# A change to a kernel

A Trainium2 kernel in Tile for eight cores. Each change is traced through the code before it is run; then its result is given, and at the end why.

## The inputs

From the reference program:

~~~python
kernel_name = 'mk_xattn_ffn_d2_seqx_r8_1f18a5'
~~~

The reference program's inputs, by name, type and shape, before any split over the cores:

~~~text
x: bfloat16 [8, 128, 128]
ctx_768: bfloat16 [8, 128, 96]
L0_xattn_Wq: bfloat16 [128, 128]
L0_xattn_bq: bfloat16 [128]
L0_xattn_Wkv: bfloat16 [256, 96]
L0_xattn_bkv: bfloat16 [256]
L0_xattn_Wo: bfloat16 [128, 128]
L0_xattn_bo: bfloat16 [128]
L0_ffn_router_w: bfloat16 [8, 128]
L0_ffn_expert_fc: bfloat16 [8, 128, 512]
L0_ffn_expert_proj: bfloat16 [8, 128, 512]
L1_xattn_Wq: bfloat16 [128, 128]
L1_xattn_bq: bfloat16 [128]
L1_xattn_Wk: bfloat16 [96, 128]
L1_xattn_bk: bfloat16 [128]
L1_xattn_Wv: bfloat16 [96, 128]
L1_xattn_bv: bfloat16 [128]
L1_xattn_Wo: bfloat16 [128, 128]
L1_xattn_bo: bfloat16 [128]
L1_ffn_Wg: bfloat16 [128, 8]
L1_ffn_bg: bfloat16 [8]
L1_ffn_W1: bfloat16 [8, 128, 256]
L1_ffn_b1: bfloat16 [8, 256]
L1_ffn_W2: bfloat16 [8, 256, 128]
L1_ffn_b2: bfloat16 [8, 128]
~~~

## The kernel

This version passes the check below.

~~~python
import math
import concourse.tile as tile
from concourse import bass, mybir
BF = mybir.dt.bfloat16
F32 = mybir.dt.float32
U32 = mybir.dt.uint32
I32 = mybir.dt.int32
ALU = mybir.AluOpType
ACT = mybir.ActivationFunctionType
AX = mybir.AxisListType
ENG = mybir.EngineType
SCALE = 1.0 / math.sqrt(8.0)
CLAMP = 10000.0
THRESH = 4224
Z_MIN, Z_MAX = 1e-20, 1e25
def input_shard_spec():
    b = ("core_a", "core_b", "hbm")
    return {"x": (b, None, None), "ctx_768": (b, None, None)}
def kernel(tc, ins, outs):
    nc = tc.nc
    out = outs[0]
    pe, dve, act, pool = nc.tensor, nc.vector, nc.scalar, nc.gpsimd
    mm = pe.matmul
    with (
        tc.sbuf_pool(name="sb", bufs=1) as sb,
        tc.sbuf_pool(name="wk", bufs=2) as wk,
        tc.psum_pool(name="pbig", bufs=4) as pbig,
        tc.psum_pool(name="psm", bufs=2) as psm,
        tc.psum_pool(name="pacc", bufs=2) as pacc,
        tc.manual_schedule(engines={ENG.PE, ENG.DVE, ENG.Activation, ENG.Pool, ENG.SP}),
    ):
        def T(shape, dt, name):
            return sb.tile(shape, dt, name=name)
        def small(shape, dt, name):
            return psm.tile(shape, dt, name=name, tag="small")
        def bank(shape, name):
            return pbig.tile(shape, F32, name=name, tag="big")
        ident = T([128, 128], BF, "ident")
        ones = T([128, 512], BF, "ones")
        eps = T([128, 1], F32, "eps")
        iota8 = T([128, 8], F32, "iota8")
        v1 = [T([128, 16, 9], BF, f"v1_{i}") for i in range(2)]
        wkp = [T([97, 4, 136], BF, f"wkp{i}") for i in range(2)]
        bkv = T([97, 256], BF, "bkv")
        wv0 = T([97, 16, 8], BF, "wv0")
        ctxT = T([97, 128], BF, "ctxT")
        e8 = T([128, 8, 128], BF, "e8")
        xs = T([128, 128], BF, "xs")
        ctx = T([128, 96], BF, "ctx")
        wkv = T([128, 2, 96], BF, "wkv")
        wq0 = T([128, 128], BF, "wq0")
        wo0 = T([128, 128], BF, "wo0")
        rw = T([8, 128], BF, "rw")
        fc = T([128, 8, 512], BF, "fc")
        proj = T([128, 8, 512], BF, "proj")
        wq1 = T([128, 128], BF, "wq1")
        wk1 = T([97, 128], BF, "wk1")
        wv1 = T([97, 128], BF, "wv1")
        wo1 = T([128, 128], BF, "wo1")
        wg = T([128, 8], BF, "wg")
        w1 = T([128, 8, 256], BF, "w1")
        w2 = T([128, 8, 2, 128], BF, "w2")
        b1 = T([128, 256], BF, "b1")
        row = T([128, 520], BF, "row")
        ROW = {}
        off = 0
        for n, w in (("L0_xattn_bq", 128), ("L0_xattn_bo", 128),
                     ("L1_xattn_bq", 128), ("L1_xattn_bo", 128), ("L1_ffn_bg", 8)):
            ROW[n] = row[:, off:off + w]
            off += w
        def ldrow(n, dst=None):
            src = ins[n][:] if len(ins[n].shape) == 1 else ins[n][:].flatten()
            nc.sync.dma_start(out=ROW[n][0:1] if dst is None else dst, in_=src.unsqueeze(0))
        dve.memset(ones[:, 0:128], 1.0)
        dve.memset(row[:], 0.0)
        nc.sync.dma_start(out=xs[:], in_=ins["x"][0])
        pool.memset(ident[:], 1.0)
        pool.affine_select(out=ident[:], in_=ident[:], compare_op=ALU.is_equal, fill=0.0, base=0,
                           pattern=[[-1, 128]], channel_multiplier=1)
        pool.memset(b1[:], 0.0)
        b2 = T([128, 128], BF, "b2")
        pool.memset(b2[:], 0.0)
        mask4 = T([128, 4], BF, "mask4")
        pool.memset(mask4[:], 0.0)
        for p in range(4):
            pool.memset(mask4[32 * p:32 * p + 32, p:p + 1], 1.0)
        act.dma_start(out=ctx[:], in_=ins["ctx_768"][0])
        nc.sync.dma_start(out=wkv[:], in_=ins["L0_xattn_Wkv"].rearrange("(a p) c -> p a c", p=128))
        nc.sync.dma_start(out=wq0[:], in_=ins["L0_xattn_Wq"][:, :])
        ldrow("L0_xattn_bkv", bkv[96:97, :])
        act.preload_act_table_set("natural_log_exp_and_others")
        ldrow("L0_xattn_bq")
        nc.sync.dma_start(out=wo0[:], in_=ins["L0_xattn_Wo"][:, :])
        ldrow("L0_xattn_bo")
        nc.sync.dma_start(out=rw[:], in_=ins["L0_ffn_router_w"][:, :])
        nc.sync.dma_start(out=wk1[0:96, :], in_=ins["L1_xattn_Wk"][:, :])
        ldrow("L1_xattn_bk", wk1[96:97, :])
        nc.sync.dma_start(out=wv1[0:96, :], in_=ins["L1_xattn_Wv"][:, :])
        ldrow("L1_xattn_bv", wv1[96:97, :])
        nc.sync.dma_start(out=wq1[:], in_=ins["L1_xattn_Wq"][:, :])
        ldrow("L1_xattn_bq")
        ldrow("L1_xattn_bo")
        nc.sync.dma_start(out=wo1[:], in_=ins["L1_xattn_Wo"][:, :])
        nc.sync.dma_start(out=wg[:], in_=ins["L1_ffn_Wg"][:, :])
        ldrow("L1_ffn_bg")
        nc.sync.dma_start(out=b1[0:8, :], in_=ins["L1_ffn_b1"][:, :])
        nc.sync.dma_start(out=b2[0:8, :], in_=ins["L1_ffn_b2"][:, :])
        dve.memset(eps[:], 1e-5)
        dve.memset(wkp[0][:], 0.0)
        dve.memset(ctxT[96:97, :], 1.0)
        for i in range(2):
            dve.memset(v1[i][:, :, 8:9], 1.0)
        center = T([128, 128], BF, "center")
        dve.tensor_scalar(out=center[:], in0=ident[:], scalar1=-1.0 / 128, scalar2=None, op0=ALU.add)
        pool.memset(wkp[1][:], 0.0)
        pool.memset(ones[:, 128:512], 1.0)
        for e in range(0, 8, 2):
            pool.dma_start(out=proj[:, e:e + 2], in_=ins["L0_ffn_expert_proj"][e:e + 2].rearrange("e d h -> d e h"))
        for e in range(0, 8, 2):
            pool.dma_start(out=fc[:, e:e + 2], in_=ins["L0_ffn_expert_fc"][e:e + 2].rearrange("e d h -> d e h"))
        def lhs_pad(t, v):
            f = t.rearrange("c v k -> c (v k)")
            return f[:, 128 * v:128 * v + 128]
        fast = [True]
        spare = [None]
        def warm(n):
            if fast[0] and n > 0:
                if spare[0] is None:
                    spare[0] = pacc.tile([128, 512], F32, name="acc", tag="acc")
                for _ in range(n):
                    mm(spare[0][:, 0:128], lhsT=ones[:, 0:128], rhs=ones[:, 0:128], start=True, stop=True)
        def take():
            t = spare[0]
            spare[0] = None
            return pacc.tile([128, 512], F32, name="acc", tag="acc") if t is None else t
        def transpose_ps(src, rows, cols, name="tp"):
            ps = small([cols, rows], BF, name)
            pe.transpose(ps[:], src, ident[:rows, :rows])
            return ps
        def copy(eng, out_, in_):
            if eng is act:
                act.copy(out=out_, in_=in_)
            else:
                eng.tensor_copy(out=out_, in_=in_)
        def transpose(src, rows, cols, name, eng=dve):
            ps = transpose_ps(src, rows, cols)
            dst = T([cols, rows], BF, name)
            copy(eng, dst[:], ps[:])
            return dst
        def moments(src):
            st = wk.tile([128, 6], F32, name="st", tag="st")
            dve.bn_stats(out=st[:], in_=src)
            mv = wk.tile([128, 2], F32, name="mv", tag="mv")
            dve.bn_aggr(out=mv[:], in_=st[:])
            return mv
        def log_var(mv):
            lg = wk.tile([128, 1], F32, name="lg", tag="lg")
            act.activation(lg[:], mv[:, 1:2], ACT.Ln, bias=eps[:])
            return lg
        def power(lg, exponent):
            rs = wk.tile([128, 1], F32, name="rs", tag="rs")
            act.activation(rs[:], lg[:], ACT.Exp, scale=exponent)
            return rs
        def stats(src):
            mv = moments(src)
            return mv, power(log_var(mv), -0.5)
        def normal(src, mv, rs, name):
            xn = T([128, 128], BF, "xn" + name)
            dve.tensor_scalar(out=xn[:], in0=src, scalar1=mv[:, 0:1], scalar2=rs[:], op0=ALU.subtract, op1=ALU.mult)
            return xn
        def normalize(src, mv, rs, name):
            return transpose(normal(src, mv, rs, name)[:], 128, 128, "xT" + name)
        def keys(i):
            kps = bank([128, 4, 128], "kps")
            for v in range(4):
                mm(kps[:, v], lhsT=lhs_pad(wkp[i][:], v), rhs=ctxT[:], start=True, stop=True)
            k = T([128, 4, 128], BF, f"kexp{i}")
            act.copy(out=k[:].rearrange("r v m -> r (v m)"), in_=kps[:].rearrange("r v m -> r (v m)"))
            return k
        def values(i, w, eng, pl=None):
            vps = pl.tile([128, 16, 8], F32, name="vps", tag="big") if pl else small([128, 16, 8], F32, "vps")
            mm(vps[:], lhsT=ctxT[:], rhs=w, start=True, stop=True)
            copy(eng, v1[i][:, :, 0:8], vps[:])
        def query_bias(bq):
            qps = small([128, 128], F32, "qps")
            mm(qps[:], lhsT=bq, rhs=ones[:, 0:128], start=True, stop=False)
            return qps
        warm(21)
        mv, rs = stats(xs[:])
        copy(dve, ctxT[0:96, :], transpose_ps(ctx[:], 128, 96)[:])
        warm(3)
        ps = pbig.tile([96, 2, 128], BF, name="tp2", tag="big")
        for a in range(2):
            pe.transpose(ps[:, a], wkv[:, a], ident[:])
        wkvh = ps[:].rearrange("c a (h k j) -> c (a h) k j", h=8, k=2)
        bkvh = bkv[96:97, :].rearrange("o (h k j) -> o h k j", h=16, k=2)
        def pad_dst(t):
            return t.rearrange("c v (q k) -> c v q k", k=8)[:, :, 0:16:4, :]
        act.copy(out=pad_dst(wkp[0][0:96]), in_=wkvh[:, :, 0, :].rearrange("c (p v) j -> c v p j", v=4))
        act.copy(out=wv0[0:96], in_=wkvh[:, :, 1, :])
        xn = normal(xs[:], mv, rs, "0")
        dve.tensor_copy(out=pad_dst(wkp[0][96:97]), in_=bkvh[:, :, 0, :].rearrange("o (p v) j -> o v p j", v=4))
        warm(1)
        wq0T = transpose(wq0[:], 128, 128, "wq0T")
        warm(1)
        xT = transpose(xn[:], 128, 128, "xT0")
        dve.tensor_copy(out=wv0[96:97], in_=bkvh[:, :, 1, :])
        kexp0 = keys(0)
        qps = query_bias(ROW["L0_xattn_bq"])
        projT = T([128, 8, 4, 128], BF, "projT")
        def proj_task(e, eng, big=False):
            t = []
            def f():
                t.append(pbig.tile([128, 4, 128], BF, name="tppb", tag="big") if big else small([128, 4, 128], BF, "tpp"))
                for c in range(4):
                    pe.transpose(t[0][:, c], proj[:, e, c * 128:(c + 1) * 128], ident[:])
            def g():
                copy(eng, projT[:, e].rearrange("h c d -> h (c d)"), t[0][:].rearrange("h c d -> h (c d)"))
            return f, g
        recs = T([128, 2, 16], F32, "recs")
        m80 = T([128, 8], F32, "m80")
        m8 = T([128, 8], F32, "m81")
        def query(qps, xT, wqT):
            mm(qps[:], lhsT=wqT, rhs=xT[:], start=False, stop=True)
            q = wk.tile([128, 128], BF, name="q", tag="q")
            dve.tensor_copy(out=q[:], in_=qps[:])
            return q
        def mix(O, rec):
            dve.reciprocal(out=rec, in_=O[:, :, 8])
            On = wk.tile([128, 16, 8], BF, name="On", tag="On")
            dve.tensor_tensor(out=On[:], in0=O[:, :, 0:8], in1=rec.unsqueeze(2).to_broadcast([128, 16, 8]), op=ALU.mult)
            return On
        def attention(i, q, kexp, v, hook, fill, SB=None, xT=None):
            O = take()[:, 0:144].rearrange("q (h j) -> q h j", j=9)
            S = []
            for p in range(4):
                if SB:
                    S.append(SB[p] if p < 2 else bias_s(p))
                    for j in range(4):
                        mm(S[p][:, j], lhsT=fold[:, p, j], rhs=xT[:], start=False, stop=j == 3, skip_group_check=True)
                    continue
                S.append(bank([128, 4, 128], "S"))
                r = slice(32 * p, 32 * p + 32)
                for j in range(4):
                    mm(S[p][:, j], lhsT=kexp[r, j, :], rhs=q[r, :], start=True, stop=True)
            PT = []
            for p in range(4):
                pt = wk.tile([128, 512], BF, name="PT", tag="PT", bufs=4)
                act.activation(pt[:], S[p][:].rearrange("k v q -> k (v q)"), ACT.Exp, scale=SCALE)
                PT.append(pt)
            for p in range(4):
                if p < 3 or i:
                    hook(p)
                warm(fill[p])
                av(O, PT[p], v, p)
            if not i:
                hook(3)
            return mix(O, recs[:, i])
        def attention_max(q, kexp, v, clamp):
            O = take()[:, 0:144].rearrange("q (h j) -> q h j", j=9)
            for p in range(4):
                S = bank([128, 4, 128], "S")
                r = slice(32 * p, 32 * p + 32)
                for j in range(4):
                    mm(S[:, j], lhsT=q[r, :], rhs=kexp[r, j, :], start=True, stop=True)
                sc = wk.tile([128, 4, 128], F32, name="sc", tag="sc")
                dve.tensor_scalar(out=sc[:], in0=S[:], scalar1=SCALE, scalar2=None, op0=ALU.mult)
                if clamp:
                    dve.tensor_scalar(out=sc[:], in0=sc[:], scalar1=clamp, scalar2=-clamp, op0=ALU.min, op1=ALU.max)
                mx = wk.tile([128, 4], F32, name="mx", tag="mx")
                dve.tensor_reduce(out=mx[:], in_=sc[:], axis=AX.X, op=ALU.max)
                dve.tensor_tensor(out=sc[:], in0=sc[:], in1=mx[:].unsqueeze(2).to_broadcast([128, 4, 128]), op=ALU.subtract)
                P = wk.tile([128, 4, 128], BF, name="P", tag="P")
                act.activation(P[:].rearrange("q v k -> q (v k)"), sc[:].rearrange("q v k -> q (v k)"), ACT.Exp)
                ps = small([128, 4, 128], BF, "tpp")
                for j in range(4):
                    pe.transpose(ps[:, j], P[:, j], ident[:])
                pt = wk.tile([128, 512], BF, name="PT", tag="PT", bufs=4)
                dve.tensor_copy(out=pt[:], in_=ps[:].rearrange("k v q -> k (v q)"))
                av(O, pt, v, p)
            rec = wk.tile([128, 16], F32, name="rec", tag="rec")
            return mix(O, rec[:])
        def av(O, pt, v, p):
            for i in range(4):
                mm(O[:, 4 * p + i, :], lhsT=pt[:, i * 128:(i + 1) * 128], rhs=v[:, 4 * p + i, :], start=True, stop=True)
        def out0_start():
            x1 = take()[:, 0:128]
            mm(x1, lhsT=ident[:], rhs=xs[:], start=True, stop=False)
            mm(x1, lhsT=ones[:, 0:128], rhs=ROW["L0_xattn_bo"], start=False, stop=False)
            xc = small([128, 128], F32, "xc")
            mm(xc[:], lhsT=center[:], rhs=xsT, start=True, stop=False)
            mm(xc[:], lhsT=boc[:], rhs=ones[:, 0:128], start=False, stop=False)
            return x1, xc
        def out0_end(On, x1, xc, after0, after1):
            oT = transpose(On[:].rearrange("q h j -> q (h j)"), 128, 128, "oT0")
            after0()
            mm(xc[:], lhsT=woc, rhs=oT[:], start=False, stop=True)
            mm(x1, lhsT=oT[:], rhs=wo0T, start=False, stop=True)
            after1()
            xT = T([128, 128], BF, "xT1")
            dve.tensor_copy(out=xT[:], in_=xc[:])
            return xT, x1
        def ffn0(xT, x1, tail=()):
            i80 = T([128, 8], U32, "i80")
            i80f = T([128, 1], F32, "i80f")
            oh = T([128, 8], BF, "oh")
            ohs = T([128, 4], F32, "ohs")
            xe = T([128, 4, 128], BF, "xe")
            def up0(e):
                h = bank([128, 4, 128], "h")
                for c in range(4):
                    mm(h[:, c], lhsT=fc[:, e, c * 128:(c + 1) * 128], rhs=xT[:] if e < 4 else xe[:, e - 4], start=True, stop=True)
                return h
            lps = small([128, 8], F32, "lps")
            mm(lps[:], lhsT=xT[:], rhs=rwT, start=True, stop=True)
            hs = {e: up0(e) for e in range(3)}
            st = wk.tile([128, 6], F32, name="st", tag="st")
            dve.bn_stats(out=st[:], in_=x1)
            dve.max(out=m80[:], in_=lps[:])
            mv = wk.tile([128, 2], F32, name="mv", tag="mv")
            dve.bn_aggr(out=mv[:], in_=st[:])
            if fast[0]:
                dve.tensor_scalar(out=oh[:], in0=lps[:], scalar1=m80[:, 0:1], scalar2=None, op0=ALU.is_ge)
            else:
                dve.max_index(out=i80[:], in_max=m80[:], in_values=lps[:])
                dve.tensor_copy(out=i80f[:], in_=i80[:, 0:1])
                dve.tensor_scalar(out=oh[:], in0=iota8[:], scalar1=i80f[:], scalar2=None, op0=ALU.is_equal)
            x1c = wk.tile([128, 128], F32, name="nacc", tag="xacc", bufs=4)
            dve.tensor_copy(out=x1c[:], in_=x1)
            mk = small([128, 4, 128], F32, "mask")
            for e in range(4):
                mm(mk[:, e], lhsT=oh[:, e + 4:e + 5].to_broadcast([128, 128]), rhs=ident[:], start=True, stop=True)
            hs[3] = up0(3)
            sq = {}
            rl = {}
            o2 = {}
            def relu0(e, eng=act):
                r = wk.tile([128, 512], BF, name="r", tag="r", bufs=6)
                h = hs[e][:].rearrange("h c t -> h (c t)")
                if eng is act:
                    act.activation(r[:], h, ACT.Relu)
                else:
                    eng.tensor_scalar(out=r[:], in0=h, scalar1=0.0, scalar2=None, op0=ALU.max)
                rl[e] = r
            def sq0(e, eng):
                s = wk.tile([128, 512], BF, name="s", tag="s", bufs=6)
                if eng is act:
                    act.activation(s[:], rl[e][:], ACT.Square)
                else:
                    eng.tensor_tensor(out=s[:], in0=rl[e][:], in1=rl[e][:], op=ALU.mult)
                sq[e] = s
            om = []
            def down0(e):
                if e < 4:
                    o2[e] = take() if e == 3 else small([128, 128], F32, "o2s")
                elif not om:
                    om.append(take())
                o = o2[e][:, 0:128] if e < 4 else om[0][:, 0:128]
                for c in range(4):
                    mm(o, lhsT=sq[e][:, c * 128:(c + 1) * 128], rhs=projT[:, e, c],
                       start=c == 0 and e <= 4, stop=c == 3 and (e < 4 or e == 7))
            acc = [x1c[:]]
            def comb0(e):
                n = wk.tile([128, 128], F32, name="nacc", tag="xacc", bufs=4)
                o, g = (o2[e][:, 0:128], ohs[:, e:e + 1]) if e < 4 else (om[0][:, 0:128], rs2[:])
                dve.scalar_tensor_tensor(out=n[:], in0=o, scalar=g, in1=acc[0], op0=ALU.mult, op1=ALU.add)
                acc[0] = n[:]
            def mask0(a):
                dve.tensor_tensor(out=xe[:, a:a + 2], in0=mk[:, a:a + 2], in1=xT[:].unsqueeze(1).to_broadcast([128, 2, 128]), op=ALU.mult)
            relu0(0)
            lg = log_var(mv)
            relu0(1, dve)
            sq0(0, pool)
            relu0(2)
            rs2 = power(lg, -1.0)
            sq0(1, pool)
            mask0(0)
            mask0(2)
            relu0(3)
            dve.tensor_scalar(out=ohs[:], in0=oh[:, 0:4], scalar1=rs2[:], scalar2=None, op0=ALU.mult)
            hs[4] = up0(4)
            sq0(2, dve)
            relu0(4)
            hs[5] = up0(5)
            down0(0)
            hs[6] = up0(6)
            relu0(5)
            sq0(3, dve)
            comb0(0)
            sq0(4, dve)
            down0(2)
            hs[7] = up0(7)
            relu0(6)
            comb0(2)
            down0(3)
            relu0(7)
            sq0(7, act)
            sq0(5, dve)
            down0(1)
            comb0(3)
            down0(4)
            sq0(6, dve)
            down0(5)
            comb0(1)
            if tail:
                tail[0]()
            down0(6)
            down0(7)
            if tail:
                tail[1]()
            comb0(7)
            return acc[0]
        mine = T([128, 128], BF, "mine")
        def bias1(k):
            h = bank([128, 2, 2, 128], "h1")
            for c in range(2):
                mm(h[:, c], lhsT=b1[:, c::2], rhs=e8[:, 2 * k:2 * k + 2, :], start=c == 0, stop=False, skip_group_check=True)
            return h
        def ffn1(On, x2h, x2l, hb, check=None):
            y = take()[:, 0:128]
            if check:
                check[0]()
            mm(y, lhsT=ones[:, 0:128], rhs=ROW["L1_xattn_bo"], start=True, stop=False)
            mm(y, lhsT=ident[:], rhs=x2h[:], start=False, stop=False)
            mm(y, lhsT=ident[:], rhs=x2l[:], start=False, stop=False)
            hb.append(bias1(2))
            o2 = []
            def bias2(e, n, o):
                o = o[:, 0:128 * n]
                for j in range(n):
                    mm(o[:, 128 * j:128 * j + 128], lhsT=e8[:, e + j], rhs=b2[:], start=j == 0, stop=False, skip_group_check=True)
                o2.extend(o[:, 128 * j:128 * j + 128] for j in range(n))
            oT = transpose(On[:].rearrange("q h j -> q (h j)"), 128, 128, "oT1")
            warm(2)
            hb.append(bias1(3))
            mm(y, lhsT=oT[:], rhs=wo1[:], start=False, stop=True)
            mv = moments(y)
            rs = power(log_var(mv), -0.5)
            x3 = T([128, 128], F32, "x3")
            dve.tensor_copy(out=x3[:], in_=y)
            act.preload_act_table(ACT.Gelu)
            if check:
                check[1]()
            lps = small([128, 8], F32, "lps")
            mm(lps[:], lhsT=ones[:, 0:128], rhs=bgp[0][:], start=True, stop=False)
            mm(lps[:], lhsT=ones[:, 0:128], rhs=bgp[1][:], start=False, stop=False)
            warm(18)
            if check:
                check[2]()
            xT = normalize(x3[:], mv, rs, "3")
            b01 = take()
            b23 = take()
            bias2(0, 1, b01)
            lpa = b01[:, 128:136]
            mm(lpa, lhsT=ones[:, 0:128], rhs=bgp[0][:], start=False, stop=False, skip_group_check=True)
            mm(lpa, lhsT=ones[:, 0:128], rhs=bgp[1][:], start=False, stop=False, skip_group_check=True)
            def up1(k):
                for j in range(2):
                    for c in range(2):
                        mm(hb[k][:, c, j], lhsT=w1[:, 2 * k + j, c::2], rhs=xT[:], start=False, stop=c == 1 and j == 1, skip_group_check=True)
            mm(lps[:], lhsT=xT[:], rhs=wgp[0][:], start=False, stop=False)
            mm(lps[:], lhsT=xT[:], rhs=wgp[1][:], start=False, stop=True)
            mm(lpa, lhsT=xT[:], rhs=wgp[0][:], start=False, stop=False, skip_group_check=True)
            mm(lpa, lhsT=xT[:], rhs=wgp[1][:], start=False, stop=True, skip_group_check=True)
            up1(0)
            bias2(1, 1, small([128, 128], F32, "o2s"))
            up1(1)
            bias2(2, 2, b23)
            up1(2)
            i8 = T([128, 8], U32, "i81")
            i8f = T([128, 2], F32, "i8f")
            th = T([128, 8], F32, "th")
            mk = T([128, 8], F32, "mk")
            mk2 = T([128, 8], F32, "mk2")
            rt = T([128, 8], F32, "rt")
            ge = T([128, 8], F32, "ge")
            zz = T([128, 1], F32, "zz")
            sm = T([128, 1], F32, "sm")
            dn = T([128, 1], F32, "dn")
            gl = {}
            def gelu(k, j=None):
                if k not in gl:
                    gl[k] = wk.tile([128, 2, 2, 128], BF, name="gl", tag="gl", bufs=4)
                if j is None:
                    act.activation(gl[k][:].rearrange("h a b t -> h (a b t)"), hb[k][:].rearrange("h a b t -> h (a b t)"), ACT.Gelu)
                else:
                    act.activation(gl[k][:, :, j], hb[k][:, :, j], ACT.Gelu)
            dve.max(out=m8[:], in_=lps[:])
            dve.max_index(out=i8[:], in_max=m8[:], in_values=lps[:])
            act.activation(th[:], lpa, ACT.Tanh, scale=-1.0, bias=m8[:, 0:1])
            gelu(0, 0)
            gelu(0, 1)
            dve.tensor_copy(out=i8f[:], in_=i8[:, 0:2])
            dve.tensor_scalar(out=th[:], in0=th[:], scalar1=1.0, scalar2=None, op0=ALU.add)
            dve.tensor_scalar(out=mk[:], in0=iota8[:], scalar1=i8f[:, 0:1], scalar2=None, op0=ALU.is_equal)
            dve.reciprocal(out=rt[:], in_=th[:])
            dve.scalar_tensor_tensor(out=mk2[:], in0=iota8[:], scalar=i8f[:, 1:2], in1=mk[:], op0=ALU.is_equal, op1=ALU.add)
            dve.scalar_tensor_tensor(out=ge[:], in0=rt[:], scalar=0.5, in1=mk2[:], op0=ALU.subtract, op1=ALU.mult, accum_out=sm[:])
            r4 = T([128, 4], F32, "r4")
            pool.tensor_tensor(out=r4[:], in0=rt[:, 0:4], in1=rt[:, 4:8], op=ALU.add)
            pool.tensor_tensor(out=r4[:, 0:2], in0=r4[:, 0:2], in1=r4[:, 2:4], op=ALU.add)
            pool.tensor_tensor(out=zz[:], in0=r4[:, 0:1], in1=r4[:, 1:2], op=ALU.add)
            pool.tensor_scalar(out=zz[:], in0=zz[:], scalar1=1e-9, scalar2=-4e-9, op0=ALU.mult, op1=ALU.add)
            pool.tensor_tensor(out=zz[:], in0=zz[:], in1=sm[:], op=ALU.add)
            acc_ = {}
            def down1(e):
                for c in range(2):
                    mm(o2[e], lhsT=gl[e // 2][:, c, e % 2], rhs=w2[:, e, c], start=False, stop=c == 1, skip_group_check=True)
            def comb1(e):
                n = wk.tile([128, 128], F32, name="nacc", tag=f"yacc{e % 2}", bufs=2)
                if e > 1:
                    dve.scalar_tensor_tensor(out=n[:], in0=o2[e], scalar=ge[:, e:e + 1], in1=acc_[e % 2][:], op0=ALU.mult, op1=ALU.add)
                else:
                    dve.tensor_scalar(out=n[:], in0=o2[e], scalar1=ge[:, e:e + 1], scalar2=None, op0=ALU.mult)
                acc_[e % 2] = n
            down1(0)
            bias2(4, 2, bank([128, 512], "o2b"))
            down1(1)
            up1(3)
            comb1(0)
            comb1(1)
            gelu(1)
            down1(2)
            down1(3)
            bias2(6, 2, bank([128, 512], "o2b"))
            comb1(2)
            comb1(3)
            dve.reciprocal(out=dn[:], in_=zz[:])
            for k in (2, 3):
                gelu(k)
                down1(2 * k)
                down1(2 * k + 1)
                comb1(2 * k)
                comb1(2 * k + 1)
            xa = T([128, 128], F32, "xa")
            dve.scalar_tensor_tensor(out=xa[:], in0=acc_[0][:], scalar=dn[:], in1=x3[:], op0=ALU.mult, op1=ALU.add)
            dve.scalar_tensor_tensor(out=mine[:], in0=acc_[1][:], scalar=dn[:], in1=xa[:], op0=ALU.mult, op1=ALU.add)
        def split(x):
            hi = T([128, 128], BF, "hi")
            lo = T([128, 128], BF, "lo")
            pool.tensor_copy(out=hi[:], in_=x)
            pool.tensor_tensor(out=lo[:], in0=x, in1=hi[:], op=ALU.subtract)
            return hi, lo
        pt = [proj_task(e, act if e in (3, 5, 6, 7) else dve, e > 2) for e in range(8)]
        boc = T([128, 128], BF, "boc")
        bs = T([128, 1], F32, "bs")
        pool.iota(iota8[:], pattern=[[1, 8]], base=0, channel_multiplier=0, allow_small_or_imprecise_dtypes=True)
        pool.tensor_copy(out=pad_dst(wkp[1][:]), in_=wk1[:].rearrange("c (p v j) -> c v p j", p=4, v=4))
        prep = T([128, 392], BF, "prep")
        wo0T, woc, xsT, rwT = prep[:, 0:128], prep[:, 128:256], prep[:, 256:384], prep[:, 384:392]
        wgp = [T([128, 8], BF, f"wgp{i}") for i in range(2)]
        bgp = [T([128, 8], BF, f"bgp{i}") for i in range(2)]
        for w, parts, n in ((wg[:], wgp, "w"), (ROW["L1_ffn_bg"], bgp, "b")):
            f = T([128, 8], F32, "tenth" + n)
            pool.tensor_scalar(out=f[:], in0=w, scalar1=0.1, scalar2=None, op0=ALU.mult)
            pool.tensor_copy(out=parts[0][:], in_=f[:])
            pool.tensor_tensor(out=parts[1][:], in0=f[:], in1=parts[0][:], op=ALU.subtract)
        q = query(qps, xT, wq0T[:])
        dve.tensor_reduce(out=bs[:], in_=ROW["L0_xattn_bo"], axis=AX.X, op=ALU.add)
        dve.tensor_scalar(out=bs[:], in0=bs[:], scalar1=-1.0 / 128, scalar2=None, op0=ALU.mult)
        dve.tensor_scalar(out=boc[:], in0=ROW["L0_xattn_bo"], scalar1=bs[:], scalar2=None, op0=ALU.add)
        values(0, wv0[:].rearrange("c h j -> c (h j)"), act)
        def hook0(p):
            if p == 0:
                pt[0][0]()
                pt[0][1]()
                ps = small([128, 392], F32, "prep")
                mm(ps[:, 256:384], lhsT=xs[:], rhs=ident[:], start=True, stop=True)
                mm(ps[:, 0:128], lhsT=wo0[:], rhs=ident[:], start=True, stop=True)
                mm(ps[:, 128:256], lhsT=wo0[:], rhs=center[:], start=True, stop=True)
                mm(ps[:, 384:392], lhsT=rw[:], rhs=ident[0:8, 0:8], start=True, stop=True)
                dve.tensor_copy(out=prep[:], in_=ps[:])
            elif p < 3:
                pt[p][0]()
                pt[p][1]()
            else:
                pt[3][0]()
                pt[4][0]()
        wqb = T([128, 128], BF, "wqb")
        bqm = T([128, 4], BF, "bqm")
        fold = T([128, 4, 4, 128], BF, "fold")
        fps = {}
        def fold_mm(p):
            fps[p] = bank([128, 4, 128], "fold")
            r = slice(32 * p, 32 * p + 32)
            mm(fps[p][:], lhsT=wqb[r, :], rhs=kv1[0][r], start=True, stop=True)
        def fold_copy(p):
            act.copy(out=fold[:, p], in_=fps[p][:])
        def bias_s(p):
            S = bank([128, 4, 128], "S")
            for j in range(4):
                mm(S[:, j], lhsT=kexp1[:, j, :], rhs=bqm[:, p:p + 1].to_broadcast([128, 128]), start=j == 0, stop=False, skip_group_check=True)
            return S
        On = attention(0, q, kexp0, v1[0], hook0, (2, 1, 1, 0))
        pt[3][1]()
        pt[4][1]()
        pt[5][0]()
        pt[5][1]()
        x1, xc = out0_start()
        def after0():
            wps = bank([128, 129], "wqb")
            mm(wps[:, 0:128], lhsT=wq1[:], rhs=ident[:], start=True, stop=True)
            mm(wps[:, 128:129], lhsT=ROW["L1_xattn_bq"], rhs=ones[:, 0:1], start=True, stop=True)
            dve.tensor_copy(out=wqb[:], in_=wps[:, 0:128])
            dve.tensor_scalar(out=bqm[:], in0=mask4[:], scalar1=wps[:, 128:129], scalar2=None, op0=ALU.mult)
            pt[6][0]()
            pt[6][1]()
        def after1():
            pt[7][0]()
            pt[7][1]()
        xT, x1 = out0_end(On, x1, xc, after0, after1)
        kv1 = []
        def tail0():
            kv1.append(keys(1))
        def tail1():
            for p in range(4):
                fold_mm(p)
            fold_copy(0)
        x2 = ffn0(xT, x1, (tail0, tail1))
        kexp1 = kv1[0]
        pool.dma_start(out=w1[:], in_=ins["L1_ffn_W1"].rearrange("e d h -> d e h"))
        x2h, x2l = split(x2)
        pool.tensor_copy(out=e8[:], in_=ident[:, 0:8].unsqueeze(2).to_broadcast([128, 8, 128]))
        pool.dma_start(out=w2[:], in_=ins["L1_ffn_W2"].rearrange("e (h c) d -> h e c d", c=2))
        mv = moments(x2)
        lg = log_var(mv)
        values(1, wv1[:], dve)
        rs = power(lg, -0.5)
        for p in (1, 2, 3):
            fold_copy(p)
        warm(13)
        SB = [bias_s(0)]
        warm(4)
        xT = normalize(x2, mv, rs, "2")
        SB.append(bias_s(1))
        hb = []
        def hook1(p):
            if p in (1, 2):
                hb.append(bias1(p - 1))
        On = attention(1, None, kexp1, v1[1], hook1, (0, 0, 0, 0), SB, xT)
        okc = T([128, 1], I32, "okc")
        below = T([128, 32], F32, "below")
        above = T([128, 32], F32, "above")
        good = T([128, 33], BF, "good")
        okp = []
        def check_rows():
            r = recs[:].rearrange("q l h -> q (l h)")
            pool.tensor_scalar(out=below[:], in0=r, scalar1=1.0 / Z_MIN, scalar2=None, op0=ALU.is_lt)
            pool.tensor_scalar(out=above[:], in0=r, scalar1=1.0 / Z_MAX, scalar2=None, op0=ALU.is_gt)
            pool.tensor_tensor(out=good[:, 0:32], in0=above[:], in1=below[:], op=ALU.mult)
            pool.tensor_scalar(out=good[:, 32:33], in0=m80[:, 0:1], scalar1=m80[:, 1:2], scalar2=None, op0=ALU.is_gt)
        def check_sum():
            okp.append(small([1, 33], F32, "okp"))
            mm(okp[0][:], lhsT=ones[:, 0:1], rhs=good[:], start=True, stop=True)
        def check_count():
            with nc.allow_low_precision("a count up to 4224"):
                dve.tensor_reduce(out=okc[0:1, :], in_=okp[0][:], axis=AX.X, op=ALU.add)
        ffn1(On, x2h, x2l, hb, check=(check_rows, check_sum, check_count))
        nok = nc.values_load(okc[0:1, 0:1], engines=[ENG.PE, ENG.DVE, ENG.Activation, ENG.Pool, ENG.SP], min_val=0, max_val=4224)
        with tc.If(nok < THRESH, preferred_fallthrough_block=False):
            fast[0] = False
            act.preload_act_table_set("natural_log_exp_and_others")
            mv, rs = stats(xs[:])
            xT = normalize(xs[:], mv, rs, "s0")
            On = attention_max(query(query_bias(ROW["L0_xattn_bq"]), xT, wq0T[:]), kexp0, v1[0], None)
            x1, xc = out0_start()
            xT, x1 = out0_end(On, x1, xc, lambda: None, lambda: None)
            x2 = ffn0(xT, x1)
            mv, rs = stats(x2)
            x2h, x2l = split(x2)
            xT = normalize(x2, mv, rs, "s2")
            On = attention_max(query(query_bias(ROW["L1_xattn_bq"]), xT, wq1[:]), kexp1, v1[1], CLAMP)
            ffn1(On, x2h, x2l, [bias1(0), bias1(1)])
        half = [T([32, 8, 2, 128], BF, f"every{h}") for h in range(2)]
        with tc.collective(replica_groups=[list(range(8))], shared_outs=half, sems=2) as cc:
            for h in range(2):
                cc.remote_dma_broadcast_einops(half[h], mine[64 * h:64 * h + 64, :], remote_sem=cc.sems[h],
                                               repeat="R (p two) f -> S p R two f", sizes={"two": 2})
            for h in range(2):
                cc.wait_inc(cc.sems[h], 16, acquire=[half[h]])
        for h in range(2):
            nc.sync.dma_start(out=out[:, 64 * h:64 * h + 64, :].rearrange("b (p two) d -> p b (two d)", two=2),
                              in_=half[h].rearrange("p b two d -> p b (two d)"))
~~~

## The check

Each version is built for the chip and then run in the instruction-level simulator with its race detector on. The run must end, and the outputs must be finite and agree with the reference within bounds. A version can fail by a data race, a semaphore race, a deadlock, NaN or inf, wrong values, a read of memory that it has not written, or a refusal by the build. The simulator fills memory that was never written with NaN and refuses most reads of bytes that still belong to an earlier tile. Tile gives a tile its slot at its first write; tiles of one tag take their slots in the order in which the code first writes them, while other ready work may be reordered; a deadlock over slots is found when the kernel is built.

## Change 1, to the kernel above

~~~diff
--- before.py
+++ after.py
@@ -316,6 +316,8 @@
             hs = {e: up0(e) for e in range(3)}
             st = wk.tile([128, 6], F32, name="st", tag="st")
             dve.bn_stats(out=st[:], in_=x1)
+            if tail:
+                tail[2]()
             dve.max(out=m80[:], in_=lps[:])
             mv = wk.tile([128, 2], F32, name="mv", tag="mv")
             dve.bn_aggr(out=mv[:], in_=st[:])
@@ -541,7 +543,7 @@
             pool.tensor_copy(out=hi[:], in_=x)
             pool.tensor_tensor(out=lo[:], in0=x, in1=hi[:], op=ALU.subtract)
             return hi, lo
-        pt = [proj_task(e, act if e in (3, 5, 6, 7) else dve, e > 2) for e in range(8)]
+        pt = [proj_task(e, act if e in (4, 6, 7) else dve, e > 2) for e in range(8)]
         boc = T([128, 128], BF, "boc")
         bs = T([128, 1], F32, "bs")
         pool.iota(iota8[:], pattern=[[1, 8]], base=0, channel_multiplier=0, allow_small_or_imprecise_dtypes=True)
@@ -550,16 +552,18 @@
         wo0T, woc, xsT, rwT = prep[:, 0:128], prep[:, 128:256], prep[:, 256:384], prep[:, 384:392]
         wgp = [T([128, 8], BF, f"wgp{i}") for i in range(2)]
         bgp = [T([128, 8], BF, f"bgp{i}") for i in range(2)]
-        for w, parts, n in ((wg[:], wgp, "w"), (ROW["L1_ffn_bg"], bgp, "b")):
-            f = T([128, 8], F32, "tenth" + n)
-            pool.tensor_scalar(out=f[:], in0=w, scalar1=0.1, scalar2=None, op0=ALU.mult)
-            pool.tensor_copy(out=parts[0][:], in_=f[:])
-            pool.tensor_tensor(out=parts[1][:], in0=f[:], in1=parts[0][:], op=ALU.subtract)
+        def tenths():
+            for w, parts, n in ((wg[:], wgp, "w"), (ROW["L1_ffn_bg"], bgp, "b")):
+                f = T([128, 8], F32, "tenth" + n)
+                pool.tensor_scalar(out=f[:], in0=w, scalar1=0.1, scalar2=None, op0=ALU.mult)
+                pool.tensor_copy(out=parts[0][:], in_=f[:])
+                pool.tensor_tensor(out=parts[1][:], in0=f[:], in1=parts[0][:], op=ALU.subtract)
         q = query(qps, xT, wq0T[:])
         dve.tensor_reduce(out=bs[:], in_=ROW["L0_xattn_bo"], axis=AX.X, op=ALU.add)
         dve.tensor_scalar(out=bs[:], in0=bs[:], scalar1=-1.0 / 128, scalar2=None, op0=ALU.mult)
         dve.tensor_scalar(out=boc[:], in0=ROW["L0_xattn_bo"], scalar1=bs[:], scalar2=None, op0=ALU.add)
         values(0, wv0[:].rearrange("c h j -> c (h j)"), act)
+        start0 = []
         def hook0(p):
             if p == 0:
                 pt[0][0]()
@@ -573,17 +577,19 @@
             elif p < 3:
                 pt[p][0]()
                 pt[p][1]()
+                if p == 2:
+                    start0.extend(out0_start())
             else:
-                pt[3][0]()
-                pt[4][0]()
-        wqb = T([128, 128], BF, "wqb")
+                for e in (3, 4, 5):
+                    pt[e][0]()
+        wqb = T([128, 129], BF, "wqb")
         bqm = T([128, 4], BF, "bqm")
         fold = T([128, 4, 4, 128], BF, "fold")
         fps = {}
         def fold_mm(p):
             fps[p] = bank([128, 4, 128], "fold")
             r = slice(32 * p, 32 * p + 32)
-            mm(fps[p][:], lhsT=wqb[r, :], rhs=kv1[0][r], start=True, stop=True)
+            mm(fps[p][:], lhsT=wqb[r, 0:128], rhs=kv1[0][r], start=True, stop=True)
         def fold_copy(p):
             act.copy(out=fold[:, p], in_=fps[p][:])
         def bias_s(p):
@@ -594,21 +600,18 @@
         On = attention(0, q, kexp0, v1[0], hook0, (2, 1, 1, 0))
         pt[3][1]()
         pt[4][1]()
-        pt[5][0]()
-        pt[5][1]()
-        x1, xc = out0_start()
+        wps = []
         def after0():
-            wps = bank([128, 129], "wqb")
-            mm(wps[:, 0:128], lhsT=wq1[:], rhs=ident[:], start=True, stop=True)
-            mm(wps[:, 128:129], lhsT=ROW["L1_xattn_bq"], rhs=ones[:, 0:1], start=True, stop=True)
-            dve.tensor_copy(out=wqb[:], in_=wps[:, 0:128])
-            dve.tensor_scalar(out=bqm[:], in0=mask4[:], scalar1=wps[:, 128:129], scalar2=None, op0=ALU.mult)
+            wps.append(take())
+            mm(wps[0][:, 0:128], lhsT=wq1[:], rhs=ident[:], start=True, stop=True)
+            mm(wps[0][:, 128:129], lhsT=ROW["L1_xattn_bq"], rhs=ones[:, 0:1], start=True, stop=True)
+            pt[5][1]()
             pt[6][0]()
             pt[6][1]()
         def after1():
             pt[7][0]()
             pt[7][1]()
-        xT, x1 = out0_end(On, x1, xc, after0, after1)
+        xT, x1 = out0_end(On, *start0, after0, after1)
         kv1 = []
         def tail0():
             kv1.append(keys(1))
@@ -616,8 +619,12 @@
             for p in range(4):
                 fold_mm(p)
             fold_copy(0)
-        x2 = ffn0(xT, x1, (tail0, tail1))
+        def middle():
+            dve.tensor_copy(out=wqb[:], in_=wps[0][:, 0:129])
+            pool.tensor_tensor(out=bqm[:], in0=mask4[:], in1=wqb[:, 128:129].to_broadcast([128, 4]), op=ALU.mult)
+        x2 = ffn0(xT, x1, (tail0, tail1, middle))
         kexp1 = kv1[0]
+        tenths()
         pool.dma_start(out=w1[:], in_=ins["L1_ffn_W1"].rearrange("e d h -> d e h"))
         x2h, x2l = split(x2)
         pool.tensor_copy(out=e8[:], in_=ident[:, 0:8].unsqueeze(2).to_broadcast([128, 8, 128]))
~~~

### Trace

**Step 1. The hunks in order.**
- `ffn0`: calls `tail[2]()` on DVE between `bn_stats` and `max`.
- `pt`: the Activation set changes from (3, 5, 6, 7) to (4, 6, 7), so tasks 3 and 5 copy on DVE and task 4 on Activation.
- `tenths()`: wraps the Pool work that writes `wgp` and `bgp`; it is now called after `ffn0`.
- `hook0(2)`: calls `out0_start()`, which takes one "acc" tile (`x1`) and one "small" tile (`xc`). `hook0(3)` starts tasks 3, 4 and 5, all tag "big".
- `wqb` becomes [128, 129]; `fold_mm` reads `wqb[r, 0:128]`.
- `after0`: `wps` comes from `take()` (tag "acc") instead of `bank`. Its evacuation moves to `middle()`, and `bqm` is computed on Pool from `wqb[:, 128:129]`.

**Step 2. The `tail[2]` call and its operands.** The first `ffn0` call passes three entries, so index 2 exists. The fallback call `ffn0(xT, x1)` has `tail=()`, and `if tail:` skips it. `middle` copies `wps[0][:, 0:129]` from PSUM on DVE into bf16 SBUF, which is a legal read. The Pool instruction reads `mask4` and `wqb`, both SBUF. The Trainium skill's PSUM page bars GpSimd from PSUM, and no operand here is there. The 129th column is written by the DVE copy before Pool reads it, a dependency through a tracked tile.

**Step 3. Who writes `wqb` and `bqm` before their readers?** `fold_mm` runs in `tail1`, late in `ffn0`, and `bias_s` runs after `ffn0`. `middle` is traced near the start of `ffn0`, ahead of both. The bias column is now rounded to bf16 before the multiply, but `bqm` was already bf16 and `mask4` holds only 0 and 1, so the value is the same. Closed by `mask4[32 * p:32 * p + 32, p:p + 1], 1.0`.

**Step 4. `tenths()`.** The readers of `wgp` and `bgp` are all in `ffn1`, called well after `tenths()`. `wg` and `row` stay allocated in `sb`. The f32 tiles `tenthw` and `tenthb` are made once. Nothing reads early.

**Step 5. The "small" tag, two slots.** In `hook0(0)`, task 0 and `prep` take small tiles, each with its DVE copy behind it. In `hook0(1)` and `hook0(2)`, tasks 1 and 2 do the same. Then `xc` takes a slot and holds it until `dve.tensor_copy(out=xT[:], in_=xc[:])` in `out0_end`. Meanwhile the other slot serves task 2 and then the `oT0` transpose, each evacuated by a DVE copy that does not depend on `xc`. Tasks 3 to 7 are big. `lps` and `mk` follow the `xc` copy. This tag flows.

**Step 6. The "big" tag, four slots.** The four `S` tiles are released by four Exp instructions, issued before the hooks. Tasks 3, 4 and 5 then hold three slots and task 6 takes the fourth. Task 3 and 4 copies come after `attention`, and the task 5 copy comes in `after0` before task 6. Task 7 needs one released slot, and its predecessors' copies are already traced. No cycle.

**Step 7. The "acc" tag, two slots, by hand.** `warm(21)` finds `spare[0] is None` and makes tile A0; the later `warm` calls write it. `attention(0, ...)` starts with `O = take()[:, 0:144]`, which returns A0 and sets the spare to None. The fill tuple is still `(2, 1, 1, 0)`.
- p=0: `hook0(0)`, then `warm(2)`: spare None, so A1 is created and written. Slots: A0 and A1, both used. Then `av` writes O columns for heads 0 to 3.
- p=1: `hook0(1)`, then `warm(1)`: writes A1. Then `av` for heads 4 to 7.
- p=2: `hook0(2)` now calls `out0_start()`. Its `take()[:, 0:128]` returns A1 and sets spare to None; three matmul groups follow, two of them into `x1` and `xc`. Then `warm(fill[2])` is `warm(1)`: `fast[0]` is True, n is 1, spare is None, so a third tile A2 is requested with tag "acc", and a PE matmul is its first write.

Before the change, `out0_start()` came after `attention`, so this `warm(1)` still found A1 as the spare.

**Step 8. Can A2 get a slot there?** A2 needs A0 or A1 to be released, which follows all accessors of the tile.
- A0 is O. Still ahead are `av(O, PT[2], v, 2)` and `av(O, PT[3], v, 3)` on PE, and then the DVE reads in `mix`. Both `av` calls are traced after the `warm(1)` matmul on the same engine.
- A1 is `x1`. Still ahead are `mm(x1, lhsT=oT[:], rhs=wo0T, start=False, stop=True)` on PE, which needs `oT` and so `On` and so `mix(O)`, and then the reads in `ffn0`, `bn_stats` and the `x1c` copy.

So PE, if held to the written order, stops at the `warm(1)` matmul for a slot that only later PE work can free. That is a closed cycle.

**Step 9. Is PE held to the written order?** The context is entered with `tc.manual_schedule(engines={ENG.PE, ENG.DVE, ENG.Activation, ENG.Pool, ENG.SP})`, naming PE. The kernel's hand interleaving, such as `hs[4] = up0(4)` placed after the Relus that free its bank, fits that order. The definition of `manual_schedule` is not printed. If the scheduler could defer the warm matmul past both `av` calls and `mix`, A2 would take O's slot, and `after0`'s `take()` would return A2 for `wps`. That is the only way out.

**Step 10. The rest of "acc", were that escape open.** `wps` and `x1` would hold both slots until `middle` and the `x1c` copy in `ffn0`. `down0(3)` and `down0(4)` then take new ones, after those reads. `wps` matmuls each use `start=True, stop=True` and neither accumulates, so the cleared bits of the bank do no harm. In the fallback, `attention_max` does not call hooks, and `warm` is off because `fast[0]` is False. Nothing else fails.

**Step 11. Weighing.** Values, operands and the other two PSUM tags hold. The one fault is the third "acc" tile requested at p=2 while O and `x1` both remain unfinished, with the release of either standing behind the waiting matmul on PE. It depends on no timing if the manual order is kept, and the build's slot check would be expected to report it. The forecast is a deadlock over the slots of tag "acc"; the residual doubt is whether the scheduler may defer the warm matmul.

Verdict before the run: it deadlocks (chance of passing: 10 in 100).

### Result

The version deadlocked.

~~~text
concourse.bass_interp.DeadlockException: Deadlock detected!
Tile acc_351 (needed by I-352, InstMatmult from kernel.py::131) is waiting for a slot of tag 'acc' (without tag= or offset=, a tile's tag is its name) of pool 'pacc' (bufs=2); all of that tag's slots are held by acc_192, acc_322.
If the tiles on a line above must be live at the same time, raise bufs= for their tag or give some of them another tag.
Core 0, ins I-353, InstMatmult from kernel.py::285 deadlocked waiting for instruction I-352, InstMatmult from kernel.py::131 to start in instruction I-353
Core 0, ins I-354, InstMatmult from kernel.py::285 deadlocked waiting for instruction I-353, InstMatmult from kernel.py::285 to start in instruction I-354
Core 0, ins I-355, InstMatmult from kernel.py::285 deadlocked waiting for instruction I-353, InstMatmult from kernel.py::285 to start in instruction I-355
Core 0, ins I-357, InstMatmult from kernel.py::285 deadlocked waiting for instruction I-353, InstMatmult from kernels/tile_own_8
~~~

## Trying a fix

Steps 7 and 8 found it: acc_351 is A2, I-352 at line 131 the `warm(1)` matmul, and the holders acc_192 and acc_322 are O and `x1`. I-353 at line 285 is likely the first blocked `av` matmul. Dropping that unread filler removes the third request.

~~~diff
--- before.py
+++ after.py
@@ -598,5 +598,5 @@
                 mm(S[:, j], lhsT=kexp1[:, j, :], rhs=bqm[:, p:p + 1].to_broadcast([128, 128]), start=j == 0, stop=False, skip_group_check=True)
             return S
-        On = attention(0, q, kexp0, v1[0], hook0, (2, 1, 1, 0))
+        On = attention(0, q, kexp0, v1[0], hook0, (2, 1, 0, 0))
         pt[3][1]()
         pt[4][1]()
~~~

With `fill[2]` at 0, O and `x1` are the only acc tiles until `after0`, where `wps` takes O's slot once `mix` has read it. `middle` and the `x1c` copy free both slots before `down0(3)` and `down0(4)`. The patch adds no tile and no space, and nothing read the warm result. Tags small and big recount without a cycle. A fault hidden behind the first, in the moved copies, is the remaining risk. Chance of passing: 88 in 100.

The patched version passed the check.

The pass confirms that the patch cures the fault for the check. It gives up one filler matmul, whose result nothing reads, and keeps the whole change, early `out0_start()` included. The patched version was not run on a chip. Starting `out0_start()` in `hook0(3)`, behind the last `warm` of that attention, is another place to mend, at the price of a later start; no run tested it.

## Why change 1 failed

The deciding rule is from the message and the code: a tile needs a free slot at its first write, and PE keeps its written order here, so a matmul that waits for a slot also holds back the later matmuls that would free one.

In the kernel before the change, `out0_start()` stood after `attention`. The `warm(1)` at p=2 therefore still found the spare made at p=0 and asked for no new tile, and only later did `x1` take that spare.

On a chip. The build stops while the instructions are being ordered, so no program exists and nothing reaches a chip.

The trace in hindsight. The forecast of the deadlock was right. Steps 7 and 8 decided it. Step 9 left open whether PE keeps the written order; the chain in the message settles that it does.

Step 7 is false in one phrase: "three matmul groups follow, two of them into `x1` and `xc`". `out0_start` issues four matmuls, two into `x1` and two into `xc`, which open two groups. The verdict does not rest on it.

Step 10's account of the later "acc" tiles could not be tested by the failing run, but the patched version passed with those lines unchanged.

To carry over. When a call that takes a PSUM tile moves into a loop where a helper lazily makes a tile of the same tag, count the live tiles of that tag at each later call of the helper, and check whether their last uses stand behind it on the same in-order engine.
